# A change to a kernel

A Trainium2 kernel in raw Bass. Each change is traced through the code before it is run; then its result is given, and at the end why.

## The inputs

From the reference program:

~~~python
kernel_name = 'mk_lm_tower_d2_tok_ids768_r4_d96c30'
~~~

The reference program's inputs, by name, type and shape:

~~~text
x: int32 [16, 256]
L0_tok_embedding: float32 [8000, 192]
L0_tok_pos_enc: float32 [256, 192]
L0_tok_ln_g: float32 [4, 192]
L0_tok_ln_b: float32 [4, 192]
L0_tok_Win: float32 [4, 384, 192]
L0_tok_b_in: float32 [4, 384]
L0_tok_convw: float32 [4, 192, 4]
L0_tok_convb: float32 [4, 192]
L0_tok_Wd: float32 [4, 192, 192]
L0_tok_bd: float32 [4, 192]
L0_tok_WB: float32 [4, 192, 192]
L0_tok_bB: float32 [4, 192]
L0_tok_WC: float32 [4, 192, 192]
L0_tok_bC: float32 [4, 192]
L0_tok_Wout: float32 [4, 192, 192]
L0_tok_bout: float32 [4, 192]
L0_attn_Wq: float32 [192, 768]
L0_attn_Wk: float32 [192, 768]
L0_attn_Wv: float32 [192, 384]
L0_attn_Wg: float32 [192, 384]
L0_attn_Wo: float32 [384, 192]
L0_attn_gn_weight: float32 [384]
L0_attn_gn_bias: float32 [384]
L0_ffn_slots: float32 [64, 192]
L0_ffn_scale: float32 [64]
L0_ffn_fc1_weight: float32 [64, 192, 768]
L0_ffn_fc1_bias: float32 [64, 768]
L0_ffn_fc2_weight: float32 [64, 768, 192]
L0_ffn_fc2_bias: float32 [64, 192]
L0_ffn_norm_weight: float32 [192]
L1_attn_qkv_w: float32 [576, 192]
L1_attn_qkv_b: float32 [576]
L1_attn_qkv_B: float32 [576, 192]
L1_attn_proj_w: float32 [192, 192]
L1_attn_proj_b: float32 [192]
L1_attn_proj_B: float32 [192, 192]
L1_ffn_fc1_w: float32 [768, 192]
L1_ffn_fc1_b: float32 [768]
L1_ffn_fc2_w: float32 [192, 768]
L1_ffn_fc2_b: float32 [192]
L1_ffn_gate_pair: float32 [6, 2, 192]
L1_ffn_atom_in_w: float32 [5, 768, 192]
L1_ffn_atom_in_b: float32 [5, 768]
L1_ffn_atom_out_w: float32 [5, 192, 768]
L1_ffn_atom_out_b: float32 [5, 192]
L1_ffn_balance_bias: float32 [6, 2]
~~~

## The kernel

This version passes the check below. Parts that the changes do not touch are left out, as marked.

~~~python
from contextlib import ExitStack
import concourse.bass as bass
import numpy as np
from concourse import mybir
F32 = mybir.dt.float32
I32 = mybir.dt.int32
ALU = mybir.AluOpType
ACT = mybir.ActivationFunctionType
AX_X = mybir.AxisListType.X
P = 128
B, S, D = 16, 256, 192
V = 8000
L = 4
TAPS = 4
HD = D // 2
TILES = B * S // P
GT = 4
NG = TILES // GT
GB = 2
N = GT * P
# ... lines 21 to 28 left out
SLOTS, FF = 64, 768
FC = FF // P
RING = 4
H1, HD1 = 12, 16
HG = 3
QG = H1 // HG
HR = 32
UN = GB * QG
# ... lines 37 to 43 stand in the diff
            return ctx.enter_context(nc.sbuf_tensor(name, shape, dt))
        def sem(name):
            return ctx.enter_context(nc.semaphore(name))
        banks = ctx.enter_context(nc.psum_tensor("banks", [P, 8, 512], F32))
        X = sb("X", [P, TILES, D])
        tok_i = sb("tok_i", [P, TILES], I32)
        tok_neg = sb("tok_neg", [P, TILES], I32)
# ... lines 51 to 57 stand in the diff
        vare = sb("vare", [P, GT])
        rstd = sb("rstd", [P, GT])
        wait_slot = sb("wait_slot", [P, 1])
        xn = sb("xn", [P, GT, D])
        hT = sb("hT", [HD, 2, N])
        w_arena = sb("w_arena", [P, 12960])
        arena = sb("arena", [P, 16384])
        def carve(area, start):
            at = [start]
            def take(parts, *shape):
                n = int(np.prod(shape))
                v = area[0:parts, at[0]:at[0] + n]
                at[0] += n
                assert at[0] <= area.shape[1], (at[0], area.shape)
                names = "abcd"[:len(shape)]
                if len(shape) == 1:
                    return v
                return v.rearrange("p (" + " ".join(names) + ") -> p " + " ".join(names),
                                   **{n_: s_ for n_, s_ in zip(names[1:], shape[1:])})
            return take
# ... lines 78 to 83 left out
        ta = carve(arena, 0)
        upad = [ta(HD, 2, GB, S + TAPS - 1) for _ in range(2)]
        uc = ta(HD, 2, N)
        sv = [ta(HD, 2, N) for _ in range(2)]
        dec = ta(HD, 2, N)
        Bs = ta(HD, 2, N)
        Cs = ta(HD, 2, N)
# ... lines 91 to 96 stand in the diff
        wv = rw(HD, 2, HV)
        wg = rw(HD, 2, HV)
        wo = rw(P, NCH, D)
        rot_cos = [rw(P, S) for _ in range(2)]
# ... lines 101 to 129 left out
        sln2 = sb("sln2", [SLOTS, 2])
        slT_junk = sb("slots_squared", [SLOTS, D])
        ring1 = [sb(f"ring1_{r}", [HD, 2, FF]) for r in range(RING)]
        ring2 = [sb(f"ring2_{r}", [P, FC, D]) for r in range(RING)]
# ... lines 134 to 140 stand in the diff
        n2 = ca(P, GT)
        n2c = ca(P, GT)
        rn = ca(P, GT)
        mx = ca(SLOTS, GB)
# ... lines 145 to 147 left out
        rden = ca(SLOTS, GB)
        cmx = ca(P, GT)
        Cl = ca(P, GT, SLOTS)
        csum = ca(P, GT)
# ... lines 152 to 160 stand in the diff
        wqk = aw(HD, 2, 2 * QG * QT)
        wv1 = aw(HD, 2, D)
        wp1 = aw(HD, 2, D)
        qkb = aw(QT, 2 * QG)
        vb1 = aw(P, D)
        pb1 = aw(P, D)
        assert 2 * 2 * QG * QT + 4 * D + 2 * QG + 2 * D <= 3200
        da = carve(arena, 0)
        qkT = [[da(QT, N) for _ in range(2 * QG)] for _ in range(2)]
        va = [da(P, GT, H1, HD1 + 1) for _ in range(2)]
        pT = [da(P, HG, 2, S) for _ in range(2)]
# ... lines 172 to 177 stand in the diff
        fw = carve(w_arena, 3200)
        w1f = fw(HD, 2, FF)
        w2f = fw(P, FC, D)
        b1f = fw(P, FC)
# ... lines 182 to 210 left out
        s_const = sem("constants_ready")
# ... lines 212 to 223 left out
        s_xn = sem("ln_xn_ready")
        s_tr = sem("transposed_in_psum")
        s_hT = sem("hT_evacuated")
# ... lines 227 to 230 left out
        s_reset = sem("decay_reset")
        s_inp = sem("scan_input_ready")
        s_scan = sem("scan_done")
# ... lines 234 to 240 stand in the diff
        s_qkp = sem("qk_in_psum")
        s_rot = sem("rotary_products_ready")
        s_radd = sem("rotary_sum_ready")
# ... lines 244 to 281 left out
        s_yv = sem("slot_inputs_ready")
        s_trY = sem("slot_inputs_transposed")
        s_YT = sem("slot_inputs_evacuated")
# ... lines 285 to 296 stand in the diff
        s_aw = sem("attention_weights_loaded")
        s_qb = sem("query_bias_scaled")
# ... lines 299 to 304 stand in the diff
        s_p2 = sem("shifted_scores_in_psum")
        s_ex = sem("probabilities_ready")
# ... lines 307 to 309 left out
        s_pb = sem("projection_bias_added")
# ... lines 311 to 331 left out
        def wait(eng, s_, v):
            if not isinstance(v, int) or v > 0:
                eng.wait_ge(s_, v)
# ... lines 335 to 343 left out
        def ln_rstd(pool, q):
            pool.wait_ge(s_var, q + 1)
            pool.tensor_tensor(rstd[:, :], vare[:, :], mhalf[:, 0:GT], ALU.pow).then_inc(s_rstd, 1)
# ... lines 347 to 359 left out
        def flip(pe, o, x, idn, first):
            if first:
                return pe.matmul(o, x, idn, start=True, stop=True)
            return pe.transpose(o, x, idn)
        block = ctx.enter_context(nc.Block())
        NT = L * NG
# ... lines 366 to 374 left out
        GN_VAR = 12 + 2 + 3
        GN_STEPS = GN_VAR + 3 + 6
# ... lines 377 to 384 left out
        Q_MIX = NT + NG
        AW = 6 * 16
        Q_ATT = Q_MIX + NG
# ... lines 388 to 396 left out
        def group_jobs(first, more, more2):
            jobs = {}
# ... lines 399 to 410 left out
        def run_attention(eng, body):
            def base(g):
                return JOBS_FIRST + JOBS * g - 2
            body(0, 0, JOBS_FIRST, group_jobs(True, True, True))
            with eng.Fori(0, (NG - 4) // 2) as k:
                body(2 * k + 1, 1, base(2 * k + 1), group_jobs(False, True, True))
                body(2 * k + 2, 0, base(2 * k + 2), group_jobs(False, True, True))
            body(NG - 3, 1, base(NG - 3), group_jobs(False, True, True))
            body(NG - 2, 0, base(NG - 2), group_jobs(False, True, False))
            body(NG - 1, 1, base(NG - 1) - 2, group_jobs(False, False, False))
# ... lines 421 to 442 left out
        def _(sp):
# ... lines 444 to 454 left out
            for dst, name in ((slots, "slots"), (slot_scale, "slot_scale"), (b1, "b1"), (b2, "b2")):
                sp.dma_start(dst, A[name]).then_inc(s_cw, 16)
            sp.dma_start(normw, A["normw"].rearrange("(o d) -> o d", o=1).broadcast_to((P, D))).then_inc(s_cw, 16)
            for r in range(RING):
                sp.dma_start(ring1[r][:, :, :], A["fc1"][r]).then_inc(s_w1[r], 16)
                sp.dma_start(ring2[r][:, :, :], A["fc2"][r]).then_inc(s_w2[r], 16)
            for l in range(1, L):
                sp.wait_ge(s_uvp, l * NG * 4)
                sp.dma_start(win, A["win"][l]).then_inc(s_win, 16)
                sp.wait_ge(s_zp, l * NG * 6)
                sp.dma_start(wzbc, A["wzbc"][l]).then_inc(s_wzbc, 16)
                sp.wait_ge(s_wop, l * NG)
                sp.dma_start(wout, A["wout"][l]).then_inc(s_wout, 16)
            for dst, name in ((wqk, "wqk"), (wv1, "wv1"), (wp1, "wp1"), (qkb, "qkb")):
                sp.wait_ge(s_res, TOK_DONE)
                sp.dma_start(dst, A[name]).then_inc(s_aw, 16)
            for dst, name in ((vb1, "vb1"), (pb1, "pb1")):
                sp.dma_start(dst, A[name].rearrange("(o d) -> o d", o=1).broadcast_to((P, D))).then_inc(s_aw, 16)
            sp.wait_ge(s_rres, 2 * NG)
            for dst, name in ((w1f, "w1f"), (w2f, "w2f"), (b1f, "b1f"), (atom_b1, "atom_b1"), (atom_b2, "atom_b2"),
                              (gates, "gates"), (balance, "balance")):
                sp.dma_start(dst, A[name]).then_inc(s_fw, 16)
            sp.dma_start(b2f, A["b2f"].rearrange("(o d) -> o d", o=1).broadcast_to((P, D))).then_inc(s_fw, 16)
            sp.dma_start(atom_in[RING], A["atom_in"][RING]).then_inc(s_fw, 16)
            sp.dma_start(atom_out[RING], A["atom_out"][RING]).then_inc(s_fw, 16)
            with sp.Fori(1, SLOTS // RING) as k:
                for r in range(RING):
                    n = RING * k + r
                    sp.wait_ge(s_fc1, n - RING + 1)
                    sp.dma_start(ring1[r][:, :, :], A["fc1"][bass.ds(n, 1)].rearrange("o p k f -> p (o k) f")
                                 ).then_inc(s_w1[r], 16)
# ... lines 486 to 491 stand in the diff
                sp.dma_start(atom_out[a], A["atom_out"][a]).then_inc(s_atom, 16)
            sp.wait_ge(s_je, JOBS_TAIL + 2)
            for n in range(NCLS):
                sp.dma_start(cls_x[n * B:(n + 1) * B, :], X[n:n + 1, ::2, :]).then_inc(s_clsg, 16)
            rows_out = out.rearrange("(t p) d -> p t d", p=P)
            with sp.Fori(0, NG) as g:
                sp.wait_ge(s_eres, 2 * g + 2)
                for t in range(GT):
                    lo = NCLS if t % 2 == 0 else 0
                    sp.dma_start(rows_out[lo:, bass.ds(g * GT + t, 1), :],
                                 X[lo:, bass.ds(g * GT + t, 1), :]).then_inc(s_out, 16)
            sp.wait_ge(s_fin, 2)
            for n in range(NCLS):
                sp.dma_start(out.rearrange("(b t) d -> t b d", b=B)[n], fin[1][n * B:(n + 1) * B, :]).then_inc(s_out, 16)
            sp.wait_ge(s_out, 16 * (TILES + NCLS))
# ... lines 507 to 515 stand in the diff
            def gather(g):
                for t in range(g * GT, (g + 1) * GT):
                    pool.indirect_dma_start(X[:, t, :], None, A["emb"],
                                            bass.IndirectOffsetOnAxis(ap=tok_fix[:, t:t + 1], axis=0)
                                            ).then_inc(s_gath[g], 16)
            gather(0)
            gather(1)
# ... lines 523 to 528 stand in the diff
                    ln_rstd(pool, j + 2)
                    q = j + 2
                    pool.wait_ge(s_xn, (q + 1) * GT)
                    if isinstance(q, int) and q == 0:
# ... lines 533 to 535 left out
                    pool.tensor_tensor(xg, xg, bb, ALU.add).then_inc(s_bout, 1)
            run_tok(pool, step)
            def ret(g, cur, prev):
                if cur:
                    for h in range(H0):
                        for w in range(2):
                            n = 12 * g + 2 * h + w
                            pool.wait_ge(s_rot, 3 * n + 3)
                            pool.tensor_tensor(qk[w][h % 2], qk[w][h % 2], swp[w], ALU.add).then_inc(s_radd, 1)
# ... lines 545 to 560 left out
            def add_bias(g, q0, bias, done):
                pool.wait_ge(s_xn, GT * (q0 + g + 1))
# ... lines 563 to 572 stand in the diff
                ln_rstd(pool, Q_FFN + g)
                add_bias(g, Q_FFN, b2f, s_b2f)
            for n, sl in enumerate((slice(0, 1), slice(1, 4))):
# ... lines 576 to 581 left out
        def _(dve):
            dve.wait_ge(s_idx, 16)
            dve.tensor_scalar(tok_neg[:, :], tok_i[:, :], 0.0, float(V), ALU.is_lt, ALU.mult).then_inc(s_fix, 1)
            dve.wait_ge(s_fix, 1)
            dve.tensor_tensor(tok_fix[:, :], tok_neg[:, :], tok_i[:, :], ALU.add).then_inc(s_fix, 1)
# ... lines 587 to 593 left out
            dve.tensor_scalar(vec[:, :, V_NBD:V_NBD + 2], vec[:, :, V_BD:V_BD + 2], -1.0, None,
                              ALU.mult).then_inc(s_nbd, 1)
# ... lines 596 to 599 left out
            dve.tensor_scalar(slots, slots, sln2[:, 1:2], slot_scale, ALU.mult, ALU.mult).then_inc(s_sl, 1)
            dve.wait_ge(s_pos, 16)
            def scan_part(j):
# ... lines 603 to 606 left out
                dve.tensor_tensor(inp, Bs, uc, ALU.mult).then_inc(s_inp, 1)
                dve.wait_ge(s_reset, j + 1)
                dve.wait_ge(s_inp, j + 1)
                dve.tensor_tensor_scan(hs.rearrange("p k n -> p (k n)"), dec.rearrange("p k n -> p (k n)"),
# ... lines 611 to 617 stand in the diff
                def col(c):
                    return vec[:, bass.ds(lay, 1), c:c + 1].rearrange("p a b -> p (a b)")
# ... lines 620 to 623 left out
                for k in range(2):
                    dve.tensor_scalar(ucv[k], u[:, k, :, 3:3 + S], col(V_CW + 2 * 3 + k), col(V_CB + k),
                                      ALU.mult, ALU.add).then_inc(s_conv, 1)
                for n, tap in enumerate((2, 1, 0)):
                    for k in range(2):
                        dve.wait_ge(s_conv, 8 * j + 2 * n + k + 1)
# ... lines 630 to 642 stand in the diff
                    scan_part(j - 2)
                if 1 in on:
                    conv_part(j - 1, 1 - par)
                if 2 in on:
                    residual_part(j - 2)
                if -2 in on:
                    q = j + 2
                    if isinstance(q, int) and q < NG:
                        dve.wait_ge(s_gath[q], 16 * GT)
                        for b in range(GB):
                            xb = X[:, q * GT + 2 * b:q * GT + 2 * b + 2, :]
                            dve.tensor_tensor(xb, xb, pos[:, :, :], ALU.add).then_inc(s_emb, 1)
# ... lines 655 to 686 left out
            def gn_stats(g):
                base = GN_STEPS * g
# ... lines 689 to 700 left out
            def gn_var(g):
                base = GN_STEPS * g + 14
# ... lines 703 to 708 left out
            def gn_apply(g):
                base = GN_STEPS * g + GN_VAR
# ... lines 711 to 730 left out
            def ret_residual(g):
                dve.wait_ge(s_rop, g + 1)
                for i in range(2):
                    xt = X[:, bass.ds(g * GT + 2 * i, 2), :]
# ... lines 735 to 775 left out
            def weighted_norm(i, par):
# ... lines 777 to 780 left out
                for t in range(GT):
                    xt = X[:, bass.ds(i * GT + t, 1), :].rearrange("p a d -> p (a d)")
# ... lines 783 to 787 left out
            def combine_weights(g):
                dve.wait_ge(s_cexp, g + 1)
                dve.reduce_sum(csum, Cl, AX_X).then_inc(s_csum, 1)
# ... lines 791 to 793 left out
                dve.tensor_tensor(Cl, Cl, per_tile(crec, SLOTS), ALU.mult).then_inc(s_cn, 1)
            def unit_tokens(i, par):
# ... lines 796 to 799 left out
                for t in range(GT):
                    dve.tensor_scalar(tokn[:, t, :], xw[par][:, t, :], rn[:, t:t + 1], None, ALU.mult).then_inc(s_tokn, 1)
            def slot_inputs(g):
# ... lines 803 to 805 left out
                wait(dve, s_trY, g)
                for b in range(GB):
                    dve.tensor_scalar(yv[:, b, :], banks[0:SLOTS, 6, b * D:(b + 1) * D], rden[:, b:b + 1], None,
                                      ALU.mult).then_inc(s_yv, 1)
            def mix(i, par, cur, prev):
# ... lines 811 to 816 left out
                if cur:
                    unit_tokens(i, par)
                if prev:
# ... lines 820 to 840 stand in the diff
                    for i in range(2):
                        xt = X[:, bass.ds((g - 1) * GT + 2 * i, 2), :]
# ... lines 843 to 853 stand in the diff
            def values(par, t, n):
                job_wait(n)
                dve.tensor_tensor(va[par][:, t, :, 0:HD1], banks[:, 6, 0:D].rearrange("p (h d) -> p h d", h=H1),
                                  vb1.rearrange("p (h d) -> p h d", h=H1), ALU.add).then_inc(s_je, 1)
# ... lines 858 to 861 left out
            def att_residual(g, b, n):
                job_wait(n)
                dve.wait_ge(s_pb, g + 1)
                xt = X[:, bass.ds(g * GT + 2 * b, 2), :]
                dve.tensor_tensor(xt, banks[:, 6, 0:2 * D].rearrange("p (t d) -> p t d", t=2), xt,
                                  ALU.add).then_inc(s_je, 1)
            def normalise(n_b):
                dve.wait_ge(s_av, QG * (n_b + 1))
# ... lines 870 to 872 left out
                dve.tensor_tensor(ao.rearrange("p n (h d) -> p (n h) d", h=H1),
                                  banks[:, 7, 0:2 * H1 * (HD1 + 1)].rearrange("p (m e) -> p m e", e=HD1 + 1)[:, :, 0:HD1],
                                  ssum.rearrange("p n (h o) -> p (n h) o", o=1).broadcast_to((P, 2 * H1, HD1)),
                                  ALU.mult).then_inc(s_ao, 1)
            def att(g, par, base, jobs):
                for u in range(UN):
                    U = UN * g + u
                    dve.wait_ge(s_p1, U + 1)
                    dve.reduce_max(smx, banks[:, 0:HG, :].rearrange("p h (n m) -> p h n m", n=2), AX_X).then_inc(s_smx, 1)
                    dve.wait_ge(s_smx, U + 1)
                    dve.tensor_scalar(mt.rearrange("p n (h r) -> p n h r", r=HR)[:, :, :, HD1],
                                      smx.rearrange("p h n -> p n h"), -1.0, None, ALU.mult).then_inc(s_neg, 1)
                    if (u, 1) in jobs:
                        kind, item, n = jobs[u, 1]
                        if kind == "v":
                            values(1 - par, item, base + n)
                        elif kind == "proj":
                            att_residual(g - item, item, base + n)
                    if u == 5:
                        normalise(GB * g)
                    if u == 1 and not (isinstance(g, int) and g == 0):
                        normalise(GB * g - 1)
                    if u == 3 and (UN - 1, 3) in jobs:
                        norm_stats(g + 2)
                    if u == 4 and (UN - 1, 3) in jobs:
                        norm_apply(g + 2, s_jp, base)
                    _, _, n = jobs[u, 2]
                    job_wait(base + n)
                    wait(dve, s_p2, U)
                    dve.tensor_tensor(qa, qkT[par][u % QG][:, (u // QG) * S:(u // QG + 1) * S], banks[0:QT, 6, 0:S],
                                      ALU.add).then_inc(s_je, 1)
# ... lines 904 to 974 left out
            def ffn(g, par, cur, prev):
                if cur and not (isinstance(g, int) and g == NG - 1):
                    ffn_norm(g + 1)
                if prev:
                    dve.wait_ge(s_f2, g)
                    dve.wait_ge(s_b2f, g)
                    for i in range(2):
                        xt = X[:, bass.ds((g - 1) * GT + 2 * i, 2), :]
# ... lines 983 to 994 left out
        def _(act):
# ... lines 996 to 1062 left out
            def mix(i, par, cur, prev):
                g = i - 1
                if prev:
                    act.wait_ge(s_nmx, g + 1)
                    wait(act, s_tre, g)
                    wait(act, s_yv, 2 * g)
# ... lines 1069 to 1073 left out
                if cur:
                    act.wait_ge(s_xw, i + 1)
                    wait(act, s_n2c, i)
                    wait(act, s_n2, GT * i)
                    for t in range(GT):
                        act.activation(sq[:, t, :], xw[par][:, t, :], ACT.Square, accum_out=n2[:, t:t + 1]).then_inc(s_n2, 1)
                if prev:
                    act.wait_ge(s_tre, g + 1)
                    wait(act, s_y, g)
                    act.activation(eT, banks[:, 4, 0:GT * SLOTS].rearrange("p (t s) -> p t s", t=GT),
                                   ACT.Identity).then_inc(s_eT, 1)
                    act.wait_ge(s_trc, g + 1)
                    act.activation(CT[:, bass.ds(g * N, N)], banks[0:SLOTS, 5, :], ACT.Identity).then_inc(s_CT, 1)
# ... lines 1087 to 1091 left out
                if prev:
                    act.wait_ge(s_trY, g + 1)
                    for b in range(GB):
                        act.activation(YT[:, :, :, bass.ds(g * GB + b, 1)].rearrange("p k s o -> p k (s o)"),
                                       banks[0:HD, 7, b * 2 * SLOTS:(b + 1) * 2 * SLOTS]
# ... lines 1097 to 1112 stand in the diff
            def half_hT(k, n):
                act.wait_ge(s_jp, n + 1)
                act.activation(hT[:, k, :], banks[0:HD, 6, :], ACT.Identity).then_inc(s_je, 1)
            def qk_out(par, i, n):
# ... lines 1117 to 1119 left out
                act.activation(qkT[par][m], banks[0:QT, 6, :], ACT.Identity, bias=qkb[:, m:m + 1],
                               scale=1.0 if w else HD1 ** -0.5).then_inc(s_je, 1)
            def exps(U, par):
                act.wait_ge(s_p2, U + 1)
                wait(act, s_av, U - 1)
                act.activation(pT[par].rearrange("p h m n -> p h (m n)"), banks[:, 3:3 + HG, :],
                               ACT.Exp).then_inc(s_ex, 1)
            def att(g, par, base, jobs):
                for u in range(UN):
                    if (u, 0) in jobs:
                        _, item, n = jobs[u, 0]
                        qk_out(1 - par, item, base + n)
                    if (u, 1) in jobs and jobs[u, 1][0] == "aoT":
                        act.wait_ge(s_jp, base + jobs[u, 1][2] + 1)
                        act.activation(aoT, banks[0:HD, 6, :].rearrange("p (k n) -> p k n", k=2),
                                       ACT.Identity).then_inc(s_je, 1)
                    if u or not isinstance(g, int) or g:
                        exps(UN * g + u - 1, (u + 1) % 2)
                for k in range(2):
                    if (UN - 1 + k, 3) in jobs:
                        half_hT(k, base + jobs[UN - 1 + k, 3][2])
            act.wait_ge(s_cres, 2 * NG)
# ... lines 1142 to 1152 left out
            def ffn(g, par, cur, prev):
                if cur:
                    wait(act, s_f2, g - 1)
                    for c in range(FC):
                        act.wait_ge(s_f1, FC * g + c + 1)
# ... lines 1158 to 1161 left out
                if isinstance(g, int) and g == 0:
# ... lines 1163 to 1168 left out
                    act.activation(cls_T, banks[0:HD, 6, 0:2 * CT_N].rearrange("p (k n) -> p k n", k=2),
                                   ACT.Identity).then_inc(s_clTe, 1)
# ... lines 1171 to 1180 left out
            act.wait_ge(s_je, JOBS_TAIL + 2)
            act.wait_ge(s_fw, FW)
            plain_hT(Q_ATT, s_jp, JOBS_TAIL)
# ... lines 1184 to 1190 stand in the diff
                                   ident[0:SLOTS, 0:SLOTS])
            ins.then_inc(s_slp, 1)
            pe.wait_ge(s_slT, 1)
            def two_halves(o, w, x):
                pe.matmul(o, w(0), x(0), start=True, stop=False)
                return pe.matmul(o, w(1), x(1), start=False, stop=True)
            def wo_part(j, par):
                pe.wait_ge(s_wout, (j // NG + 1) * 16)
                pe.wait_ge(s_uve, 4 * j + 4)
                pe.wait_ge(s_res, GT * j)
                for i in range(GT):
# ... lines 1202 to 1212 stand in the diff
                pe.wait_ge(s_hT, 2 * j + 2)
                for c in range(4):
                    if not isinstance(j, int) or j >= 2:
# ... lines 1216 to 1225 stand in the diff
                        pe.wait_ge(s_uve, 4 * (j + 1) + c + 1)
                    else:
                        pe.wait_ge(s_ze, 6 * (j - 1) + (5, 6, 3, 4)[c])
                    two_halves(banks[0:HD, 4 + c % 4, :], lambda k: wzbc[:, k, c * HD:(c + 1) * HD],
                               lambda k: uc[:, k, :]).then_inc(s_zp, 1)
            def step(j, par, on):
                if 2 in on:
# ... lines 1233 to 1244 stand in the diff
                if n < GT:
                    two_halves(banks[:, 4, 0:HV], lambda k: hT[:, k, n * P:(n + 1) * P],
                               lambda k: wv[:, k, :]).then_inc(s_vgp, 1)
# ... lines 1248 to 1293 left out
            def ret(g, cur, prev):
                if cur:
                    pe.wait_ge(s_hT, 2 * (NT + g) + 2)
# ... lines 1297 to 1312 left out
                if cur:
                    pv(g, H0 - 2)
                    scores(g, H0 - 1)
                    if not (isinstance(g, int) and g == NG - 1):
                        pe.wait_ge(s_rres, 2 * g)
# ... lines 1318 to 1323 stand in the diff
                g = i - 1
                if prev:
                    pe.wait_ge(s_E, 2 * g + 2)
                    wait(pe, s_eT, g)
# ... lines 1328 to 1332 left out
                    wait(pe, s_CT, g)
# ... lines 1334 to 1337 left out
                    wait(pe, s_yv, 2 * g)
# ... lines 1339 to 1342 left out
                if cur:
                    pe.wait_ge(s_tokn, GT * (i + 1))
                    pe.wait_ge(s_hT, 2 * (Q_MIX + i))
# ... lines 1346 to 1350 left out
                    pe.wait_ge(s_hT, 2 * (Q_MIX + i) + 2)
                    wait(pe, s_E, 2 * i)
                    two_halves(banks[0:SLOTS, 2, :], lambda k: slT[:, k, :], lambda k: hT[:, k, :]).then_inc(s_lt, 1)
                    wait(pe, s_sub, i)
# ... lines 1355 to 1358 left out
                if prev:
                    pe.wait_ge(s_yv, 2 * g + 2)
                    wait(pe, s_YT, 2 * g)
                    for b in range(GB):
                        for k in range(2):
                            c = (2 * b + k) * SLOTS
                            ins = flip(pe, banks[0:HD, 7, c:c + SLOTS], yv[:, b, k * HD:(k + 1) * HD],
                                       ident[0:SLOTS, 0:SLOTS], b + k == 0)
# ... lines 1367 to 1405 stand in the diff
                                        y2[:, t // 2, :], start=True, stop=True)
                    ins.then_inc(s_co, 1)
            run_combine(pe, combine)
            def task(n):
                wait(pe, s_je, n)
# ... lines 1411 to 1416 left out
            def qk_in(i, n):
                task(n)
                m = ((i % 2) * QG + i // 2) * QT
                two_halves(banks[0:QT, 6, :], lambda k: wqk[:, k, m:m + QT], lambda k: hT[:, k, :]).then_inc(s_jp, 1)
# ... lines 1421 to 1432 left out
            def project(n):
                task(n)
                for t in range(2):
                    ins = two_halves(banks[:, 6, t * D:(t + 1) * D], lambda k: aoT[:, k, t * P:(t + 1) * P],
                                     lambda k: wp1[:, k, :])
# ... lines 1438 to 1453 stand in the diff
                pe.wait_ge(s_je, shifted)
                wait(pe, s_ex, U)
                both_scores(u, par, False)
            def values_out(U, u, par):
                b, c = u // QG, u % QG
                pe.wait_ge(s_ex, U + 1)
                if c == 0:
                    wait(pe, s_ao, U // QG if isinstance(U, int) else (U - u) // QG + b)
# ... lines 1462 to 1468 left out
            def run_job(g, base, job):
                kind, item, n = job
# ... lines 1471 to 1479 left out
                elif kind == "hT":
                    half_transpose(Q_ATT + g + 2, item, n)
            def att(g, par, base, jobs):
# ... lines 1483 to 1488 stand in the diff
                    if u >= 2 or not isinstance(g, int) or g:
                        values_out(U - 2, (u - 2) % UN, par if u >= 2 else 1 - par)
                    if (u, 1) in jobs:
                        run_job(g, base, jobs[u, 1])
                    if u >= 1 or not isinstance(g, int) or g:
                        second(U - 1, (u - 1) % UN, par if u >= 1 else 1 - par,
                               base + jobs[u - 1, 2][2] + 1 if u else base)
                    task(base + jobs[u, 2][2])
                    pe.wait_ge(s_neg, U + 1)
                    for m in range(2):
                        ins = pe.transpose(banks[0:QT, 6, m * P:(m + 1) * P], mt[:, m, :], ident[:, :])
                    ins.then_inc(s_jp, 1)
                for k in range(2):
                    if (UN - 1 + k, 3) in jobs:
                        run_job(g, base, jobs[UN - 1 + k, 3])
            pe.wait_ge(s_aw, AW)
            pe.wait_ge(s_cres, 2 * NG)
# ... lines 1506 to 1620 left out
def kernel(**a):
# ... lines 1622 to 1625 left out
    data = {
        "tok_idx": a["x"].reshape(TILES, P).T,
        "emb": t["embedding"],
        "pos": t["pos_enc"].reshape(2, P, D).transpose(1, 0, 2),
        "win": halves(t["Win"]),
        "wzbc": halves(np.concatenate([t["Wd"], t["WB"], t["WC"]], axis=1)),
# ... lines 1632 to 1638 left out
    data.update(rq=rows(r["Wq"], HD), rk=rows(r["Wk"], HD), rv=rows(r["Wv"], HD), rg=rows(r["Wg"], HD),
                ro=rows(r["Wo"], P), gnw=r["gn_weight"].reshape(NCH, P).T, gnb=r["gn_bias"].reshape(NCH, P).T,
                **retention_tables())
    f = {k[len("L0_ffn_"):]: v for k, v in a.items() if k.startswith("L0_ffn_")}
    data.update(slots=f["slots"], slot_scale=f["scale"][:, None], normw=f["norm_weight"], b2=f["fc2_bias"],
                b1=f["fc1_bias"].reshape(SLOTS, FC, P).transpose(2, 0, 1),
                fc1=f["fc1_weight"].reshape(SLOTS, 2, HD, FF).transpose(0, 2, 1, 3),
                fc2=f["fc2_weight"].reshape(SLOTS, FC, P, D).transpose(0, 2, 1, 3))
# ... lines 1647 to 1649 left out
    data.update(wqk=halves(np.concatenate([head_rows(wq), head_rows(wk)])), wv1=halves(wv), wp1=halves(m["proj_w"]),
                qkb=np.concatenate([head_rows(bq), head_rows(bk, 1)]).reshape(2 * QG, QT).T, vb1=bv, pb1=m["proj_b"])
    e = {k[len("L1_ffn_"):]: v for k, v in a.items() if k.startswith("L1_ffn_")}
    data.update(w1f=halves(e["fc1_w"]), w2f=rows(e["fc2_w"].T, P), b1f=e["fc1_b"].reshape(FC, P).T, b2f=e["fc2_b"],
# ... lines 1654 to 1657 left out
                gates=np.repeat(e["gate_pair"], B, axis=0), balance=np.repeat(e["balance_bias"], B, axis=0))
    nc = bacc.Bacc("TRN2", target_bir_lowering=False, num_devices=1)
    data = {f"in_{k}": np.ascontiguousarray(v) for k, v in data.items()}
# ... lines 1661 to 1666 stand in the diff
~~~

## The check

Each version is built for the chip and then run in the instruction-level simulator with its race detector on. The run must end, and the outputs must be finite and agree with the reference within bounds. A version can fail by a data race, a semaphore race, a deadlock, NaN or inf, wrong values, a read of memory that it has not written, or a refusal by the build. The simulator fills memory that was never written with NaN and refuses most reads of bytes that still belong to an earlier tile. The race detector takes semaphore waits and drains, with what follows from them, as order. Queue order serves between TensorE's matmuls and transposes, except in the row-tile case below; on another engine it does not order a compute instruction's write after an earlier compute instruction's read, whatever the distance. It also counts as data races, when nothing orders them, two engines on one PSUM bank and 32-partition quadrant, reads included; two matmuls from different row tiles of one tiling mode into one bank and quadrant; and two Pool instructions in which different Q7 cores both read or both write the same 16 partitions, the cores being counted from each operand's start partition. A wait on an engine's compute instruction covers its earlier compute instructions. Most reads of SBUF or PSUM bytes last written under another tensor's name are refused, padding included.

## Change 1, to the kernel above

~~~diff
--- before.py
+++ after.py
@@ -37,7 +37,7 @@
 QT = HG * HR
 NCLS, NATOMS = 6, 5
 CT_N = NCLS * B
-def build(nc, A, out, last_phase):
+def build(nc, A, out, slot_out):
     ctx = ExitStack()
     with ctx:
         def sb(name, shape, dt=F32):
@@ -51,7 +51,7 @@
         tok_fix = sb("tok_fix", [P, TILES], I32)
         pos = sb("pos", [P, 2, D])
         ident = sb("ident", [P, P])
-        ones = sb("ones", [P, 2])
+        own_rows = sb("rows_of_each_head", [QT, HG])
         mhalf = sb("mhalf", [P, 8])
         st = sb("st", [P, GT, 6])
         mv = sb("mv", [P, GT, 2])
@@ -91,6 +91,8 @@
         inp = ta(HD, 2, N)
         hs = ta(HD, 2, N)
         hc = ta(HD, 2, N)
+        hsum = ta(HD, N)
+        ysum = ta(P, GT)
         rw = carve(w_arena, 3200)
         wq = rw(HD, 2, H0 * DQK)
         wk = rw(HD, 2, H0 * DQK)
@@ -134,7 +136,6 @@
         ca = carve(arena, 0)
         CT = ca(SLOTS, B * S)
         YT = ca(HD, 2, SLOTS, B)
-        Y2T = ca(HD, 2, B, SLOTS)
         xw = [ca(P, GT, D) for _ in range(2)]
         tokn = ca(P, GT, D)
         sq = ca(P, GT, D)
@@ -152,9 +153,13 @@
         crec = ca(P, GT)
         eT = ca(P, GT, SLOTS)
         yv = ca(SLOTS, GB, D)
+        ca = carve(arena, B * S + 2 * SLOTS * B)
+        y2all = ca(SLOTS, B, D)
+        ys = [ca(HD, 2, B) for _ in range(2)]
+        hraw = [ca(B, FF) for _ in range(2)]
+        fo = ca(B, RING, D)
         hb = [ca(P, FC * B) for _ in range(2)]
         gl = [ca(P, FC * B) for _ in range(2)]
-        y2s = ca(HD, 2, GB, SLOTS)
         CTs = ca(SLOTS, N)
         y2 = ca(SLOTS, GB, D)
         aw = carve(w_arena, 0)
@@ -172,6 +177,7 @@
         mt = da(P, 2, QT)
         smx = da(P, HG, 2)
         qa = da(QT, S)
+        kd = [da(QT, HG, S) for _ in range(2)]
         ssum = da(P, 2, H1)
         ao = da(P, 2, D)
         aoT = da(HD, 2, S)
@@ -234,7 +240,9 @@
         s_hc = sem("hc_ready")
         s_conv = sem("conv_step")
         s_wop = sem("wo_in_psum")
-        s_yp = sem("y_in_psum")
+        s_hsum = sem("hc_halves_added")
+        s_yp = sem("y_products_transposed")
+        s_ysum = sem("y_ready")
         s_bout = sem("bout_added")
         s_res = sem("residual_updated")
         s_rw = sem("retention_weights_loaded")
@@ -285,12 +293,16 @@
         s_w1 = [sem(f"fc1_loaded_{r}") for r in range(RING)]
         s_w2 = [sem(f"fc2_loaded_{r}") for r in range(RING)]
         s_fc1 = sem("fc1_in_psum")
+        s_ys = sem("slot_input_copied")
+        s_hr = sem("fc1_evacuated")
+        s_ht = sem("fc1_transposed")
+        s_y2d = sem("slot_outputs_moved")
+        s_y2a = sem("slot_outputs_back")
         s_hb = sem("fc1_biased")
         s_gl = sem("gelu_ready")
         s_fc2 = sem("fc2_in_psum")
         s_y2c = sem("fc2_evacuated")
         s_cp = sem("combine_operands_copied")
-        s_t2 = sem("slot_outputs_transposed")
         s_y2 = sem("slot_outputs_ready")
         s_co = sem("mixture_out_in_psum")
         s_cres = sem("mixture_residual_updated")
@@ -299,6 +311,7 @@
         s_da = sem("attention_buffers_set")
         s_jp = sem("shared_bank_filled")
         s_je = sem("shared_bank_emptied")
+        s_kd = sem("keys_set_apart")
         s_p1 = sem("scores_for_max_in_psum")
         s_smx = sem("score_max_ready")
         s_neg = sem("score_max_negated")
@@ -486,6 +499,8 @@
                     sp.wait_ge(s_fc2, n - RING + 1)
                     sp.dma_start(ring2[r][:, :, :], A["fc2"][bass.ds(n, 1)].rearrange("o p c d -> p (o c) d")
                                  ).then_inc(s_w2[r], 16)
+            sp.wait_ge(s_y2d, SLOTS // RING * 16)
+            sp.dma_start(y2all, slot_out).then_inc(s_y2a, 16)
             for a in range(RING):
                 sp.wait_ge(s_fc2, SLOTS)
                 sp.dma_start(atom_in[a], A["atom_in"][a]).then_inc(s_atom, 16)
@@ -507,9 +522,12 @@
         @block.gpsimd
         def _(pool):
             pool.memset(ident[:, :], 0.0).then_inc(s_const, 1)
-            pool.memset(ones[:, :], 1.0).then_inc(s_const, 1)
             pool.memset(mhalf[:, :], -0.5).then_inc(s_const, 1)
-            pool.wait_ge(s_const, 3)
+            pool.memset(own_rows[:, :], 0.0).then_inc(s_const, 1)
+            for h in range(HG):
+                pool.wait_ge(s_const, 3 + h)
+                pool.memset(own_rows[h * HR:(h + 1) * HR, h:h + 1], 1.0).then_inc(s_const, 1)
+            pool.wait_ge(s_const, 3 + HG)
             pool.affine_select(out=ident[:, :], in_=ident[:, :], compare_op=ALU.not_equal, fill=1.0, base=0,
                                pattern=[[-1, P]], channel_multiplier=1).then_inc(s_const, 1)
             pool.wait_ge(s_fix, 4)
@@ -523,6 +541,10 @@
             pool.wait_ge(s_sl, 1)
             pool.tensor_tensor(sln2[:, 1:2], sln2[:, 0:1], mhalf[0:SLOTS, 0:1], ALU.pow).then_inc(s_slr, 1)
             def step(j, par, on):
+                if 2 in on:
+                    pool.wait_ge(s_hc, j - 1)
+                    wait(pool, s_yp, j - 2)
+                    pool.tensor_tensor(hsum, hc[:, 0, :], hc[:, 1, :], ALU.add).then_inc(s_hsum, 1)
                 if isinstance(j, int) and j + 4 < NG:
                     gather(j + 4)
                 if -2 in on:
@@ -563,10 +585,25 @@
                 xg = X[:, bass.ds(g * GT, GT), :]
                 pool.tensor_tensor(xg, xg, bias.rearrange("p (o d) -> p o d", o=1).broadcast_to((P, GT, D)),
                                    ALU.add).then_inc(done, 1)
+            def att(g, par, base, jobs):
+                for u in range(UN):
+                    U = UN * g + u
+                    pool.wait_ge(s_je, base)
+                    wait(pool, s_p2, U - 1)
+                    k = qkT[par][QG + u % QG][:, (u // QG) * S:(u // QG + 1) * S]
+                    pool.tensor_tensor(kd[u % 2], k.rearrange("p (o s) -> p o s", o=1).broadcast_to((QT, HG, S)),
+                                       own_rows[:, :].rearrange("p (h o) -> p h o", o=1).broadcast_to((QT, HG, S)),
+                                       ALU.mult).then_inc(s_kd, 1)
+                    if u == 3 and (UN - 1, 3) in jobs:
+                        ln_rstd(pool, Q_ATT + g + 2)
+                    if u == 4 and (UN - 1, 3) in jobs:
+                        add_bias(g + 2, Q_ATT, pb1, s_pb)
+            pool.wait_ge(s_cres, 2 * NG)
             pool.wait_ge(s_aw, AW)
-            with pool.Fori(0, NG) as g:
+            for g in range(2):
                 ln_rstd(pool, Q_ATT + g)
                 add_bias(g, Q_ATT, pb1, s_pb)
+            run_attention(pool, att)
             pool.wait_ge(s_fw, FW)
             pool.wait_ge(s_clsg, 16 * NCLS)
             for g in range(2):
@@ -611,7 +648,7 @@
                                        inp.rearrange("p k n -> p (k n)"), 0.0, ALU.mult, ALU.add).then_inc(s_scan, 1)
                 dve.wait_ge(s_scan, j + 1)
                 dve.wait_ge(s_ze, 6 * j + 6)
-                dve.wait_ge(s_yp, j)
+                dve.wait_ge(s_hsum, j)
                 dve.tensor_tensor(hc, hs, Cs, ALU.mult).then_inc(s_hc, 1)
             def conv_part(j, par):
                 lay = j // NG
@@ -630,13 +667,15 @@
                         dve.scalar_tensor_tensor(ucv[k], u[:, k, :, tap:tap + S], col(V_CW + 2 * tap + k), ucv[k],
                                                  ALU.mult, ALU.add).then_inc(s_conv, 1)
             def residual_part(j):
+                dve.wait_ge(s_yp, j + 1)
+                dve.reduce_sum(ysum, banks[:, 0, 0:GT * HD].rearrange("p (t d) -> p t d", t=GT), AX_X).then_inc(s_ysum, 1)
+                dve.wait_ge(s_ysum, j + 1)
                 dve.wait_ge(s_wop, j + 1)
-                dve.wait_ge(s_yp, j + 1)
                 dve.wait_ge(s_bout, j + 1)
                 for i in range(GT):
                     xt = X[:, bass.ds(j % NG * GT + i, 1), :].rearrange("p a d -> p (a d)")
                     dve.scalar_tensor_tensor(xt, banks[:, 2 + i // 2, (i % 2) * D:(i % 2 + 1) * D],
-                                             banks[:, 2, 2 * D + i:2 * D + i + 1], xt,
+                                             ysum[:, i:i + 1], xt,
                                              ALU.mult, ALU.add).then_inc(s_res, 1)
             def step(j, par, on):
                 if 2 in on:
@@ -820,21 +859,22 @@
                     slot_inputs(i - 1)
             dve.wait_ge(s_rres, 2 * NG)
             run_mix(mix)(dve)
-            def evacuate_fc2(n, r):
-                dve.wait_ge(s_fc2, n + 1)
-                dve.tensor_copy(Y2T[:, :, :, bass.ds(n, 1)].rearrange("p k b o -> p k (b o)"),
-                                banks[0:HD, 2 + r % 2, 0:2 * B].rearrange("p (k b) -> p k b", k=2)).then_inc(s_y2c, 1)
-            def slot(n, r, k):
-                dve.wait_ge(s_fc1, n + 1)
+            def bias_fc1(n, r):
+                dve.wait_ge(s_ht, n + 1)
                 wait(dve, s_gl, n - 1)
                 dve.tensor_tensor(hb[r % 2].rearrange("p (c b) -> p c b", c=FC),
-                                  banks[:, r % 2, 0:FC * B].rearrange("p (c b) -> p c b", c=FC),
+                                  banks[:, 4 + r % 2, 0:FC * B].rearrange("p (c b) -> p c b", c=FC),
                                   b1[:, bass.ds(n, 1), :].rearrange("p o c -> p c o").broadcast_to((P, FC, B)),
                                   ALU.add).then_inc(s_hb, 1)
+            def slot(n, r, k):
                 if not isinstance(n, int) or n >= 1:
-                    evacuate_fc2(n - 1, (r - 1) % RING)
+                    bias_fc1(n - 1, (r - 1) % RING)
+                dve.wait_ge(s_fc1, n + 1)
+                wait(dve, s_ht, n - 1)
+                dve.tensor_copy(hraw[r % 2], banks[0:B, 2 * (r % 2):2 * (r % 2) + 2, :].rearrange("p a n -> p (a n)")
+                                [:, 0:FF]).then_inc(s_hr, 1)
             run_slots(dve, slot)
-            evacuate_fc2(SLOTS - 1, RING - 1)
+            bias_fc1(SLOTS - 1, RING - 1)
             def combine(g, cur, prev):
                 if prev:
                     dve.wait_ge(s_co, g)
@@ -843,11 +883,11 @@
                         dve.tensor_tensor(xt, banks[:, i, 0:2 * D].rearrange("p (t d) -> p t d", t=2), xt,
                                           ALU.add).then_inc(s_cres, 1)
                 if cur:
-                    dve.wait_ge(s_t2, g + 1)
                     wait(dve, s_co, g)
-                    dve.tensor_tensor(y2, banks[0:SLOTS, 4, 0:GB * D].rearrange("p (b d) -> p b d", b=GB),
+                    dve.tensor_tensor(y2, y2all[:, bass.ds(g * GB, GB), :],
                                       b2.rearrange("p (o d) -> p o d", o=1).broadcast_to((SLOTS, GB, D)),
                                       ALU.add).then_inc(s_y2, 1)
+            dve.wait_ge(s_y2a, 16)
             run_combine(dve, combine)
             def job_wait(n):
                 dve.wait_ge(s_jp, n + 1)
@@ -1097,16 +1137,31 @@
                                        .rearrange("p (k s) -> p k s", k=2), ACT.Identity).then_inc(s_YT, 1)
             act.wait_ge(s_rres, 2 * NG)
             run_mix(mix)(act)
-            def slot(n, r, k):
+            def copy_input(n, r):
+                wait(act, s_fc1, n - 1)
+                act.activation(ys[r % 2], YT[:, :, bass.ds(n, 1), :].rearrange("p k o b -> p k (o b)"),
+                               ACT.Identity).then_inc(s_ys, 1)
+            def finish_slot(n, r, k):
                 act.wait_ge(s_hb, n + 1)
                 wait(act, s_fc2, n - 1)
                 act.activation(gl[r % 2], hb[r % 2], ACT.Gelu).then_inc(s_gl, 1)
+                act.wait_ge(s_fc2, n + 1)
+                if r == 0:
+                    wait(act, s_y2d, 16 * k)
+                act.activation(fo[:, r, :], banks[0:B, 6 + r % 2, 0:D], ACT.Identity).then_inc(s_y2c, 1)
+                if r == RING - 1:
+                    act.wait_ge(s_y2c, n + 1)
+                    act.dma_start(slot_out[bass.ds(RING * k, RING)].rearrange("s b d -> b s d"), fo
+                                  ).then_inc(s_y2d, 16)
+            def slot(n, r, k):
+                copy_input(n, r)
+                if not (isinstance(n, int) and n == 0):
+                    finish_slot(n - 1, (r - 1) % RING, k if r else k - 1)
+            act.wait_ge(s_YT, GB * NG)
             run_slots(act, slot)
-            act.wait_ge(s_y2c, SLOTS)
+            finish_slot(SLOTS - 1, RING - 1, SLOTS // RING - 1)
             def combine(g, cur, prev):
                 if cur:
-                    wait(act, s_t2, g)
-                    act.activation(y2s, Y2T[:, :, bass.ds(g * GB, GB), :], ACT.Identity).then_inc(s_cp, 1)
                     wait(act, s_co, g)
                     act.activation(CTs, CT[:, bass.ds(g * N, N)], ACT.Identity).then_inc(s_cp, 1)
             run_combine(act, combine)
@@ -1184,7 +1239,7 @@
             run_mix(ffn)(act)
         @block.tensor
         def _(pe):
-            pe.wait_ge(s_const, 4)
+            pe.wait_ge(s_const, 4 + HG)
             pe.wait_ge(s_sl, 2)
             for k in range(2):
                 ins = pe.transpose(banks[0:HD, 0, k * SLOTS:(k + 1) * SLOTS], slots[:, k * HD:(k + 1) * HD],
@@ -1202,11 +1257,12 @@
                     ins = two_halves(banks[:, 2 + i // 2, (i % 2) * D:(i % 2 + 1) * D],
                                      lambda k: sv[par][:, k, i * P:(i + 1) * P], lambda k: wout[:, k, :])
                 ins.then_inc(s_wop, 1)
-            def y_part(j):
-                pe.wait_ge(s_hc, j + 1)
+            def y_part(j, transposed):
+                pe.wait_ge(s_hsum, j + 1)
+                if transposed:
+                    pe.wait_ge(s_hT, 2 * (j + 4))
                 for i in range(GT):
-                    ins = two_halves(banks[:, 2, 2 * D + i:2 * D + i + 1],
-                                     lambda k: hc[:, k, i * P:(i + 1) * P], lambda k: ones[0:HD, 0:1])
+                    ins = pe.transpose(banks[:, 0, i * HD:(i + 1) * HD], hsum[:, i * P:(i + 1) * P], ident[0:HD, 0:HD])
                 ins.then_inc(s_yp, 1)
             def uv_part(j):
                 pe.wait_ge(s_win, (j // NG + 1) * 16)
@@ -1216,10 +1272,12 @@
                         pe.wait_ge(s_ze, 6 * (j - 2) + (5, 6, 3, 4)[c])
                     two_halves(banks[0:HD, 4 + c, :], lambda k: win[:, k, c * HD:(c + 1) * HD],
                                lambda k: hT[:, k, :]).then_inc(s_uvp, 1)
-            def zbc_part(j, uv_between):
+            def zbc_part(j, uv_between, between):
                 pe.wait_ge(s_wzbc, (j // NG + 1) * 16)
                 pe.wait_ge(s_conv, 8 * j + 8)
                 for c in range(6):
+                    if c == 2:
+                        between()
                     if c >= 4:
                         pe.wait_ge(s_ze, 6 * j + c - 3)
                     elif uv_between:
@@ -1233,12 +1291,16 @@
                     wo_part(j - 2, par)
                 if 0 in on:
                     uv_part(j)
-                if 2 in on:
-                    y_part(j - 2)
                 if -1 in on:
+                    wait(pe, s_ysum, j - 2)
                     transpose_group(pe, j + 1)
+                def y_between():
+                    if 2 in on:
+                        y_part(j - 2, -1 in on)
                 if 1 in on:
-                    zbc_part(j - 1, 0 in on)
+                    zbc_part(j - 1, 0 in on, y_between)
+                else:
+                    y_between()
             run_tok(pe, step)
             def vg(g, n):
                 pe.wait_ge(s_vge, 7 * g + n)
@@ -1318,6 +1380,7 @@
                         transpose_group(pe, NT + g + 1)
                     pv(g, H0 - 1)
             pe.wait_ge(s_rw, RET_W)
+            pe.wait_ge(s_ysum, NT)
             transpose_group(pe, NT)
             run_groups(pe, ret)
             def mix(i, par, cur, prev):
@@ -1367,39 +1430,45 @@
                     ins.then_inc(s_trY, 1)
             pe.wait_ge(s_rres, 2 * NG)
             run_mix(mix)(pe)
+            def fc1(n, r, k):
+                pe.wait_ge(s_w1[r], 16 * (k + 1))
+                pe.wait_ge(s_ys, n + 1)
+                wait(pe, s_hr, n - 1)
+                for a, w in ((0, 512), (1, FF - 512)):
+                    ins = two_halves(banks[0:B, 2 * (r % 2) + a, 0:w], lambda h: ys[r % 2][:, h, :],
+                                     lambda h: ring1[r][:, h, 512 * a:512 * a + w])
+                ins.then_inc(s_fc1, 1)
+            def transpose_hidden(n, r):
+                wait(pe, s_hb, n - 1)
+                pe.wait_ge(s_hr, n + 1)
+                for c in range(FC):
+                    ins = flip(pe, banks[:, 4 + r % 2, c * B:(c + 1) * B], hraw[r % 2][:, c * P:(c + 1) * P],
+                               ident[0:B, 0:B], c == 0)
+                ins.then_inc(s_ht, 1)
             def fc2(n, r, k):
                 pe.wait_ge(s_w2[r], 16 * (k + 1))
+                wait(pe, s_y2c, n - 1)
                 pe.wait_ge(s_gl, n + 1)
-                wait(pe, s_y2c, n - 1)
-                for h in range(2):
-                    for c in range(FC):
-                        ins = pe.matmul(banks[0:HD, 2 + r % 2, h * B:(h + 1) * B], ring2[r][:, c, h * HD:(h + 1) * HD],
-                                        gl[r % 2][:, c * B:(c + 1) * B], start=c == 0, stop=c == FC - 1)
+                for c in range(FC):
+                    ins = pe.matmul(banks[0:B, 6 + r % 2, 0:D], gl[r % 2][:, c * B:(c + 1) * B], ring2[r][:, c, :],
+                                    start=c == 0, stop=c == FC - 1)
                 ins.then_inc(s_fc2, 1)
             def slot(n, r, k):
-                pe.wait_ge(s_w1[r], 16 * (k + 1))
-                wait(pe, s_hb, n - 1)
-                for c in range(FC):
-                    ins = two_halves(banks[:, r % 2, c * B:(c + 1) * B], lambda h: ring1[r][:, h, c * P:(c + 1) * P],
-                                     lambda h: YT[:, h, bass.ds(n, 1), :].rearrange("p o b -> p (o b)"))
-                ins.then_inc(s_fc1, 1)
-                if not isinstance(n, int) or n >= 1:
-                    fc2(n - 1, (r - 1) % RING, k if r else k - 1)
+                if isinstance(n, int) and n == 0:
+                    fc1(n, r, k)
+                    return
+                before = (r - 1) % RING
+                transpose_hidden(n - 1, before)
+                fc1(n, r, k)
+                fc2(n - 1, before, k if r else k - 1)
             pe.wait_ge(s_YT, GB * NG)
             run_slots(pe, slot)
+            transpose_hidden(SLOTS - 1, RING - 1)
             fc2(SLOTS - 1, RING - 1, SLOTS // RING - 1)
             def combine(g, cur, prev):
-                if cur:
-                    pe.wait_ge(s_cp, 2 * g + 1)
-                    wait(pe, s_y2, g)
-                    for b in range(GB):
-                        for k in range(2):
-                            c = b * D + k * HD
-                            ins = flip(pe, banks[0:SLOTS, 4, c:c + HD], y2s[:, k, b, :], ident[0:HD, 0:HD], b + k == 0)
-                    ins.then_inc(s_t2, 1)
                 if prev:
                     pe.wait_ge(s_y2, g)
-                    pe.wait_ge(s_cp, 2 * g)
+                    pe.wait_ge(s_cp, g)
                     wait(pe, s_cres, 2 * (g - 1))
                     for t in range(GT):
                         ins = pe.matmul(banks[:, t // 2, (t % 2) * D:(t % 2 + 1) * D], CTs[:, t * P:(t + 1) * P],
@@ -1438,16 +1507,14 @@
                 ins.then_inc(s_jp, 1)
             def both_scores(u, par, first):
                 b, c = u // QG, u % QG
-                q, k = qkT[par][c], qkT[par][QG + c]
+                q, k = qkT[par][c], kd[u % 2]
                 for m in range(2):
                     for h in range(HG):
-                        r = slice(h * HR, (h + 1) * HR)
-                        cols = slice(b * S + m * P, b * S + (m + 1) * P)
                         if first:
-                            ins = pe.matmul(banks[:, h, m * S:(m + 1) * S], q[r, cols], k[r, b * S:(b + 1) * S],
-                                            start=True, stop=True)
+                            ins = pe.matmul(banks[:, h, m * S:(m + 1) * S], q[:, b * S + m * P:b * S + (m + 1) * P],
+                                            k[:, h, :], start=True, stop=True)
                         else:
-                            ins = pe.matmul(banks[:, HG + h, m * S:(m + 1) * S], k[r, cols], qa[r, :],
+                            ins = pe.matmul(banks[:, HG + h, m * S:(m + 1) * S], k[:, h, m * P:(m + 1) * P], qa,
                                             start=True, stop=True)
                 ins.then_inc(s_p1 if first else s_p2, 1)
             def second(U, u, par, shifted):
@@ -1483,6 +1550,7 @@
                 for u in range(UN):
                     U = UN * g + u
                     wait(pe, s_smx, U)
+                    pe.wait_ge(s_kd, U + 1)
                     both_scores(u, par, True)
                     if (u, 0) in jobs:
                         run_job(g, base, jobs[u, 0])
@@ -1661,6 +1729,7 @@
     A = {k[3:]: nc.dram_tensor(k, v.shape, mybir.dt.from_np(v.dtype), kind="ExternalInput").ap()
          for k, v in data.items()}
     out = nc.dram_tensor("out", (B * S, D), F32, kind="ExternalOutput").ap()
-    build(nc, A, out, 0)
+    slot_out = nc.dram_tensor("slot_out", (SLOTS, B, D), F32, kind="Internal").ap()
+    build(nc, A, out, slot_out)
     r = run_bass_kernel_spmd(nc, [data], core_ids=[0])
     return r.results[0]["out"].reshape(B, S, D)
~~~

### Trace

1. The hunks in order.
- `build` takes the DRAM tensor `slot_out` (64,16,192). `ones` gives way to `own_rows` [96,3].
- Token arena: `hsum`, `ysum`. Mixture arena: `Y2T` and `y2s` go, and a second carve at 6144 holds `y2all`, `ys`, `hraw`, `fo`, `hb`, `gl`, `CTs`, `y2`. Attention arena: `kd`.
- New semaphores `s_hsum`, `s_ysum`, `s_ys`, `s_hr`, `s_ht`, `s_y2d`, `s_y2a`, `s_kd`; `s_t2` goes.
- SP loads `y2all`. Pool: memsets, the `hsum` add, the `kd` products.
- DVE: `reduce_sum` from bank 0, `bias_fc1`, the `hraw` copy, `y2` from `y2all`. ACT: `ys`, `fo`, a store DMA.
- PE: `y_part` transposes into bank 0, slots on banks 0–7, scores over 96 rows.

2. Space, against 16384 elements.
- Token: 2072+1024+2048+6144+512+4 = 11804.
- Mixture: 6144+3072+64+1536+768+192+192+512+384 = 12864.
- Attention: 8192+1632+3072+192+6+256+1536+24+384+512 = 15806 elements, 63224 bytes of 65536. `fw` follows `aoT` directly, so all three fit.

3. `s_const`. Three memsets give 3, the head memsets 4, 5, 6, and `affine_select` 7 = `4 + HG`. The memsets starting at partitions 32 and 64 put Q7 core 0 on partitions another core wrote. Are they ordered? `wait_ge(s_const, 3 + h)` stands before each and `3 + HG` after the last, so none overlaps another Pool instruction.

4. `hc` and `hsum`. At step j Pool waits `s_hc` ≥ j−1 (item j−2 written) and `s_yp` ≥ j−2 (item j−3's transposes done). At j=2 that is 1 and no wait; at j=33 (NT=32) it is 32 and 31. `scan_part(j)` waits `s_hsum` ≥ j, the add of item j−1, before rewriting `hc`. Both directions are covered.

5. Bank 0. The banks of `transpose_group` are in lines left out; the test assumes bank 0 is among them.
- `y_part(j−2)` waits `s_hT` ≥ 2(j+2), both evacuations of group j+1; `uv_part` uses the same count, 2q+2.
- `wait(pe, s_ysum, j - 2)` holds the next transposes until `reduce_sum` of item j−3 ends.
- At j=31..33 that wait is skipped. Can `y_part` overwrite an unread bank? `wo_part(j−2)` comes first and waits `s_res` ≥ 4(j−2), the residual of item j−3, which follows `wait_ge(s_ysum, j + 1)`. Closed.
- The same chain, through `s_yp`, orders the rewrite of `ysum` after the earlier residual reads.
- Each transpose takes [96,128] to [128,96], 384 columns in one bank, and all 384 are read. The sum over 96 of the added halves equals the old product with `ones`.

6. Is there a cycle in the token phase? `y_part` sits after c=0,1 of `zbc_part`, which needs `conv_part(j−1)`; DVE issues that before `residual_part`. Of the DVE step, Pool's add needs only `scan_part`, which comes first there. PE now blocks on ACT's `hT` evacuation before c=2; ACT's step order is in lines left out.

7. The overlap at 6144. `ys[0]` at 9216 lands on `n2`, `rn`, `mx`, and `hraw` on later mixture buffers. ACT gains `wait_ge(s_YT, GB * NG)`, which follows `s_trY` and the last `s_yv`, the end of DVE's `mix`. DVE's `hraw` copy waits `s_fc1`, behind PE's `s_YT` wait. All are views of `arena`, one name. The `y2all` load waits 256, behind every ACT step.

8. Slots, n=0, 1, a middle n, 63.
- `ys[n%2]`: write waits `s_fc1` ≥ n−1, read waits `s_ys` ≥ n+1.
- fc1 banks 0,1 or 2,3: write waits `s_hr` ≥ n−1. DVE reads 768 columns, 512+256, all written.
- `hraw`: rewrite waits `s_ht` ≥ n−1. Bank 4+r%2: write waits `s_hb` ≥ n−1, read `s_ht` ≥ n+1.
- `hb` waits `s_gl` ≥ n−1, `gl` waits `s_fc2` ≥ n−1, bank 6+r%2 waits `s_y2c` ≥ n−1.
- Slot 1: PE `transpose_hidden(0)` needs `s_hr` 1 from DVE slot 0; `fc1(1)` needs `s_ys` 2, which ACT issues before `finish_slot(0)`; `fc2(0)` needs `s_gl` 1, from `s_hb` 1, from `s_ht` 1. No cycle, and the three tails cover n=63.
- Shapes: fc1 is [96,16]ᵀ×[96,512]; fc2 accumulates six [128,16]ᵀ×[128,192] with `start` on c=0, alone in its bank. Every operand starts at partition 0, one row tile.

9. `s_y2d`. The Trainium skill, DMA: Bandwidth & Descriptors, warns that two DMAs in flight on one semaphore can meet a wait early. Store k is issued after `wait(act, s_y2d, 16 * k)` at r=0 of the same batch, so one is in flight at a time. That wait also frees `fo`, and `s_y2c` ≥ n+1 precedes the store. Sixteen stores give 256 and fill slots 0..63, in the order [slot, b, d] that `y2all` takes.

10. Combine. `s_cp` now rises once a group, and PE at g needs `CTs` of g−1, count g. `y2` and `CTs` rewrites wait `s_co` ≥ g. The removed `s_t2` and `s_y2c` waits guarded only `y2s` and `Y2T`. PE's writes to banks 0,1 follow `s_y2`, later on DVE than the last `hraw` copy.

11. `kd`.
- Write of U waits `s_p2` ≥ U−1, the second scores of U−2, the last reader of that slot. PE waits `s_kd` ≥ U+1, and `second(U−1)` reads `kd[(u−1)%2]`, untouched until `s_p2` reaches U.
- Keys are ready at `s_je` ≥ `base`, the count PE's `second` waits at u=0. Can it hang now that first scores depend on it? PE has issued all jobs of group g−1 by then; ACT's `half_hT` follows `exps(U−2)`, whose scores came at u=7. It resolves.
- u=3: `kd(3)`, scores, DVE `norm_stats`, Pool `ln_rstd`, then `kd(4)` needs `second(U−2)` from PE's u=3. u=4: `norm_apply` needs no `kd(5)`, so `add_bias` completes.
- ACT's rewrite of `qkT[1−par]` waits `s_jp` on a job issued after PE's `s_kd` wait, which covers Pool's reads in group g−1.
- Norms cover groups 0,1 plus g+2 for g=0..5, all eight.
- Masked keys are zero outside head h, so the 96-row product equals the old 32-row one; `qk_out` and the `qa` add write all 96 rows.

12. Weighing. No printed line gives a race, a cycle, an unwritten read or a changed value. The riskiest new access is `y_part`'s write to bank 0 in the tail steps, closed by `pe.wait_ge(s_res, GT * j)` in `wo_part`. What remains open is ACT's unprinted order in step 6, and the printed lines support a forecast that the version passes.

Verdict before the run: it passes the check (chance of passing: 69 in 100).

### Result

The version passed the check.

## Why change 1 passed

A near version failed with a data race:

~~~text
RaceCondition: Serialization hazard (Pool instruction with Q7 core 2 reading SBUF partitions 32-47 then Pool instruction with Q7 core 0 reading SBUF partitions 32-47): the earlier instruction is Pool instruction #272 and engine Pool is only synchronized with Pool instructions through #271 when the current instruction issues; two Q7 cores both reading, or both writing, the same 16 SBUF partitions at the same time can corrupt data and hang the Pool engine (seen on trn2 hardware). Make the Pool engine wait for the earlier instruction's completion before it issues the current one.
Earlier instruction:
[cut]
~~~

From that version to this one (the hunks that bear on the fault; 3 others are left out):

~~~diff
--- before.py
+++ after.py
@@ -52,5 +52,5 @@
         pos = sb("pos", [P, 2, D])
         ident = sb("ident", [P, P])
-        ones = sb("ones", [P, 2])
+        own_rows = sb("rows_of_each_head", [QT, HG])
         mhalf = sb("mhalf", [P, 8])
         st = sb("st", [P, GT, 6])
@@ -524,7 +523,10 @@
         def _(pool):
             pool.memset(ident[:, :], 0.0).then_inc(s_const, 1)
-            pool.memset(ones[:, :], 1.0).then_inc(s_const, 1)
             pool.memset(mhalf[:, :], -0.5).then_inc(s_const, 1)
-            pool.wait_ge(s_const, 3)
+            pool.memset(own_rows[:, :], 0.0).then_inc(s_const, 1)
+            for h in range(HG):
+                pool.wait_ge(s_const, 3 + h)
+                pool.memset(own_rows[h * HR:(h + 1) * HR, h:h + 1], 1.0).then_inc(s_const, 1)
+            pool.wait_ge(s_const, 3 + HG)
             pool.affine_select(out=ident[:, :], in_=ident[:, :], compare_op=ALU.not_equal, fill=1.0, base=0,
                                pattern=[[-1, P]], channel_multiplier=1).then_inc(s_const, 1)
@@ -589,8 +591,8 @@
                     pool.wait_ge(s_je, base)
                     wait(pool, s_p2, U - 1)
-                    for h in range(HG):
-                        r = slice(h * HR, (h + 1) * HR)
-                        k = qkT[par][QG + u % QG][r, (u // QG) * S:(u // QG + 1) * S]
-                        pool.tensor_tensor(kd[u % 2][r, h, :], k, ones[r, 0:1].broadcast_to((HR, S)), ALU.mult).then_inc(s_kd, 1)
+                    k = qkT[par][QG + u % QG][:, (u // QG) * S:(u // QG + 1) * S]
+                    pool.tensor_tensor(kd[u % 2], k.rearrange("p (o s) -> p o s", o=1).broadcast_to((QT, HG, S)),
+                                       own_rows[:, :].rearrange("p (h o) -> p h o", o=1).broadcast_to((QT, HG, S)),
+                                       ALU.mult).then_inc(s_kd, 1)
                     if u == 3 and (UN - 1, 3) in jobs:
                         ln_rstd(pool, Q_ATT + g + 2)
@@ -1241,5 +1240,5 @@
         @block.tensor
         def _(pe):
-            pe.wait_ge(s_const, 4)
+            pe.wait_ge(s_const, 4 + HG)
             pe.wait_ge(s_sl, 2)
             for k in range(2):
~~~

The weakest place is Pool's per-head work, where operands start at partitions 0, 32 and 64. The rule comes from the check and the message: cores are counted from each operand's start partition, and two Pool instructions in which different cores both read, or both write, the same 16 partitions need a wait between them.

The near version built `kd` with three unwaited products on `kd[u % 2][r, h, :]`. The h=1 product starts at partition 32, so its core 0 reads partitions 32-47, the current instruction of the message. The earlier one, #272, has core 2 there, so it starts at partition 0. It is likely an `add_bias` add on `X`, issued before the first unit; the message is cut and does not name it. The tensors differ, but the partitions are shared.

This version issues one product over all 96 rows from partition 0, masked by `own_rows`. Its operands start at 0 like those of `ln_rstd` and `add_bias`, so each core keeps its own partitions. The offset starts among the printed Pool lines survive only in the `own_rows` memsets, each behind `pool.wait_ge(s_const, 3 + h)`, and `pool.wait_ge(s_const, 3 + HG)` holds `affine_select` behind them. The hazard is real on trn2; this version on a chip is not run.

The trace in hindsight. Step 10 is false in one point: DVE's removed `dve.wait_ge(s_t2, g + 1)` guarded its read of PSUM bank 4, not `y2s` or `Y2T`. That read is removed too, so the verdict is unaffected. Step 3 decided it for the memsets: counts 3, then 4 to 6, then 7, with a wait before each offset start. Step 11 closed the `kd` semaphores but never asked which cores the product uses; its start at partition 0 is what separates this version from the near one, and step 12 ranked bank 0 as riskiest instead. Step 5 assumed the banks of `transpose_group`, step 6 left ACT's order open, and steps 7, 8 and 11 leaned on unprinted `run_mix`, `run_slots` and job tables. The pass settles in the simulator that the `s_hT` wait in `y_part` forms no cycle and that bank 0 is ordered.

To carry over. When a change adds Pool compute on partition slices, list each operand's start partition and compare it with the Pool instructions before and after it: a start at 32 or 64 beside a start at 0 that reaches the same partitions, both reading or both writing, needs a completion wait or an explicit drain between them even on different tensors, while one masked instruction from partition 0, among others that start at 0, needs none for this hazard.
